# A change to a kernel

A Trainium2 kernel in raw Bass. Each change is traced through the code before it is run; then its result is given, and at the end why.

## The inputs

The reference program's inputs, by name, type and shape:

~~~text
x: float32 [8, 1024, 128]
adj: float32 [1024, 1024]
L0_gnn_W1: float32 [256, 128]
L0_gnn_b1: float32 [256]
L0_gnn_g1: float32 [256]
L0_gnn_be1: float32 [256]
L0_gnn_W2: float32 [128, 256]
L0_gnn_b2: float32 [128]
L0_gnn_g2: float32 [128]
L0_gnn_be2: float32 [128]
L1_gnn_W: float32 [128, 128]
L1_gnn_b_lin: float32 [128]
L1_gnn_b: float32 [128]
L2_gnn_W1: float32 [128, 128]
L2_gnn_b1: float32 [128]
L2_gnn_W2: float32 [128, 128]
L2_gnn_b2: float32 [128]
L3_gnn_W: float32 [128, 128]
L3_gnn_a: float32 [256, 1]
~~~

## The kernel

This version passes the check below. Parts that the changes do not touch are left out, as marked.

~~~python
from contextlib import ExitStack, contextmanager
import concourse.bass as bass
from concourse import mybir
ALU = mybir.AluOpType
ACT = mybir.ActivationFunctionType
F32 = mybir.dt.float32
BF16 = mybir.dt.bfloat16
AX_X = mybir.AxisListType.X
P = 128
N = 1024
NT = N // P
RETIRED = []
@contextmanager
def semaphore(nc, name):
# ... lines 15 to 21 left out
def load_adjacency(nc, S, adj, tag="0"):
    with semaphore(nc, "adj_loaded" + tag) as adj_loaded, nc.Block() as block:
# ... lines 24 to 29 left out
def build_constants(nc, S):
    with semaphore(nc, "filled") as filled, semaphore(nc, "selected") as selected, nc.Block() as block:
# ... lines 32 to 39 left out
            nc.gpsimd.tensor_copy(S["ident16"][:, :], S["ident"][:, :]).then_inc(filled, 1)
            pool.wait_ge(filled, 3)
def clear_reflectors(nc, S):
    with semaphore(nc, "v_cleared") as v_cleared, nc.Block() as block:
# ... lines 44 to 47 left out
def build_laplacian(nc, S, gcn=False):
    A, L, ident = S["adj"], S["L"], S["ident"]
    with ExitStack() as ctx:
        tag = "g" if gcn else "l"
        sem = lambda n: ctx.enter_context(semaphore(nc, tag + n))
        turned = [ctx.enter_context(nc.psum_tensor(f"{tag}lap_turned{k}", [P, 2, 512], F32)) for k in range(2)]
        drow = ctx.enter_context(nc.psum_tensor(tag + "lap_drow", [P, 2, 512], F32))
        st = ctx.enter_context(nc.sbuf_tensor(tag + "lap_stat", [P, 12, NT], F32))
        junk = ctx.enter_context(nc.sbuf_tensor(tag + "lap_junk", [P, N], F32))
        dg = ctx.enter_context(nc.sbuf_tensor(tag + "lap_diag", [P, NT, P], F32))
        rows, cols, diag, deg, root, rinv, tmp, half, pos, dd = (st[:, i, :] for i in range(10))
        tr_done, tr_copied, summed, deg_ready, root_ready, dg_ready, row_ready = map(
            sem, ("lap_tr_done", "lap_tr_copied", "lap_summed", "lap_deg_ready", "lap_root_ready", "lap_dg_ready", "lap_row_ready"))
        chain = sem("lap_chain")
# ... lines 62 to 73 left out
                last = nc.tensor.matmul(drow[:, t // 4, (t % 4) * P:(t % 4) * P + P], S["ones"][:, :], dg[:, t, :],
                                        start=True, stop=True)
# ... lines 76 to 84 left out
        def _(dve):
            n = [0]
            def link(ins):
                n[0] += 1
                ins.then_inc(chain, 1)
                dve.wait_ge(chain, n[0])
# ... lines 91 to 102 left out
            dve.wait_ge(root_ready, 1)
# ... lines 104 to 116 left out
            for t in range(NT):
# ... lines 118 to 122 left out
                link(nc.vector.scalar_tensor_tensor(out=L[:, t, :], in0=L[:, t, :], scalar=half[:, t:t + 1],
                                                    in1=drow[:, :, :].rearrange("p a c -> p (a c)"), op0=ALU.mult, op1=ALU.mult))
                if gcn:
                    continue
                link(nc.vector.scalar_tensor_tensor(out=L[:, t, t * P:(t + 1) * P], in0=ident[:, :], scalar=dd[:, t:t + 1],
                                                    in1=L[:, t, t * P:(t + 1) * P], op0=ALU.mult, op1=ALU.add))
# ... lines 129 to 134 stand in the diff
    with ExitStack() as ctx:
        sem = lambda n: ctx.enter_context(semaphore(nc, "tri_" + n))
# ... lines 137 to 146 stand in the diff
        eS = sb("eS", [P, NB_P]); tauS = sb("tauS", [P, NB_P]); dS = sb("dS", [P, NB_P]); dq = sb("dq", [P, NB_P]); kS = sb("kS", [P, NB_P]); DS = sb("DS", [P, N])
        low = sb("low", [P, P]); half = sb("half", [P, P])
        PTa, PTb = (S["Y"][:, k, :] for k in range(2))
        ybank = ps("y", [P, 512]); rbank = ps("r", [P, 512]); kbank = ps("k", [P, 512]); pbank = ps("p", [P, 512])
        ring = [ps(f"ring{k}", [P, 512]) for k in range(4)]
# ... lines 152 to 164 stand in the diff
        panel_done, saved, window_ready, turned, turned_copied, prod_ready, updated, start_ready, low_ready, last_ready = map(
            sem, ("panel_done", "saved", "window_ready", "turned", "turned_copied", "prod_ready", "updated", "start_ready", "low_ready", "last_ready"))
        block = ctx.enter_context(nc.Block())
        LP = P // NB_P
        bodies = [(0, 0, 1, 1, NB_P), (0, 1, LP - 1, 0, NB_P)] + [(b, 0, LP, 0, NB_P) for b in range(1, NT - 1)] \
# ... lines 170 to 175 stand in the diff
        per_chunks = [len(chunks(bd[0])) if k != last_body else 0 for k, bd in enumerate(bodies)]
        count = [bd[2] for bd in bodies]
        chunks_before = [sum(per_chunks[i] * count[i] for i in range(k)) for k in range(len(bodies))]
        panels_before = [sum(count[:k]) for k in range(len(bodies))]
        xcol = lambda b: A[:, b:NT, XC:XC + 1].rearrange("p t o -> p (t o)")
        vcol = lambda b, s: A[:, b:NT, N + s:N + s + 1].rearrange("p t o -> p (t o)")
        wcol = lambda b, s: A[:, b:NT, N + NB_P + s:N + 3 * NB_P + s + 1:2 * NB_P]
        v_w = lambda b: A[:, b:NT, N:N + 2 * NB_P].rearrange("p t (f s) -> p t f s", f=2)
        w_v = lambda t, s: A[:, t, N + NB_P:N + 3 * NB_P].rearrange("p (f s) -> p f s", f=2)[:, :, 0:s]
        @block.gpsimd
        def _(pool):
            nc.gpsimd.memset(low[:, :], 1.0).then_inc(low_ready, 1)
            nc.gpsimd.memset(Mw[:, :, :], 1.0).then_inc(low_ready, 1)
            nc.gpsimd.memset(half_M[:, :, :], 0.5).then_inc(low_ready, 1)
            nc.gpsimd.memset(Hw[:, :, :], 0.0).then_inc(low_ready, 1)
            nc.gpsimd.memset(half[:, :], 0.5).then_inc(low_ready, 1)
# ... lines 192 to 195 left out
            for k, (b, it0, cnt, s0, s1) in enumerate(bodies):
                T = NT - b
                with pool.Fori(0, cnt) as it:
                    pool.wait_ge(window_ready, it + (panels_before[k] + 1))
                    for s in range(s0, s1):
                        r = s - s0
                        col = BnS[:, s, 0:T] if s else Cw[:, b:NT, 0]
# ... lines 203 to 217 stand in the diff
        @block.tensor
        def _(pe):
            def four(out, lhsT, rhs, start=True, stop=True):
                for g in range(4):
                    last = nc.tensor.matmul(out[32 * g:32 * g + 32, :], lhsT, rhs, start=start, stop=stop)
                return last
            pe.wait_ge(low_ready, 7)
            for k, (b, it0, cnt, s0, s1) in enumerate(bodies):
                T = NT - b
                with pe.Fori(0, cnt) as it:
# ... lines 228 to 230 left out
                    for s in range(s0, s1):
                        r = s - s0
                        hot = Hw[:, s, 0:1].broadcast_to([P, 32])
                        def product(t):
# ... lines 235 to 238 left out
                            if t == T - 1:
                                last.then_inc(mv_ready, 1)
                        if r:
                            pe.wait_ge(x_ready, r)
                        four(pivot(s), hot, A[:, b, XC - 1:XC + 1]).then_inc(pivot_ready, 1)
                        first = T if T <= 2 else 1
                        if not few(T):
                            for t in range(first):
                                product(t)
                        pe.wait_ge(norm_part, r + 1)
                        four(sigma, ones[:, 0:32], part[:, :]).then_inc(norm_ready, 1)
                        if few(T):
                            for t in range(first):
                                product(t)
                        if s:
                            if r:
                                pe.wait_ge(w_ready, r)
                            four(rows(s), hot, w_v(b, s)).then_inc(rows_ready, 1)
                            for t in range(T):
                                last = four(coefs(s), A[:, b + t, XC:XC + 1].broadcast_to([P, 32]), w_v(b + t, s), start=(t == 0), stop=(t == T - 1))
# ... lines 259 to 264 stand in the diff
                            tm = t1 if s else tr[:, 0:NT * 32].rearrange("p (t m) -> p t m", m=32)[:, :, 0]
                            t0 = b if s else 0
                            for t in range(T):
                                last = four(kappa(s), gx[:, b + t:b + t + 1].broadcast_to([P, 32]), tm[:, t0 + t:t0 + t + 1], start=(t == 0), stop=(t == T - 1))
                            last.then_inc(kappa_ready, 1)
                            pe.wait_ge(zh_ready, r + 1)
# ... lines 271 to 283 stand in the diff
                        continue
                    pe.wait_ge(w_ready, s1 - s0)
                    for f in range(2):
                        for t in range(T):
                            last = nc.tensor.transpose(ring[2 * f + t // 4][:, (t % 4) * P:(t % 4) * P + P],
                                                       A[:, b + t, N + NB_P * f:N + NB_P * f + 4 * NB_P], ident[:, :])
# ... lines 290 to 298 left out
            pe.wait_ge(w_ready, S_)
            pe.wait_ge(x_ready, S_)
            four(rows(NB_P - 1), Hw[:, NB_P - 1, 0:1].broadcast_to([P, 32]), w_v(NT - 1, NB_P - 1)).then_inc(rows_ready, 1)
            pe.wait_ge(last_ready, 4)
            four(sigma, ones[:, 0:32], part[:, :]).then_inc(norm_ready, 1)
            for c in range(2):
                last = nc.tensor.matmul(ring[2 + c][:, :], ones[:, :], DS[:, c * 512:(c + 1) * 512], start=True, stop=True)
            last.then_inc(norm_ready, 1)
        @block.scalar
        def _(act):
            act.wait_ge(low_ready, 7)
            for k, (b, it0, cnt, s0, s1) in enumerate(bodies):
                T = NT - b
                with act.Fori(0, cnt) as it:
# ... lines 313 to 317 left out
                    nc.scalar.activation(Hw[:, :, 0], ident[:, bass.ds(r0, NB_P)], ACT.Copy)
                    nc.scalar.activation(hot2[:, :], ident[:, bass.ds(r0, NB_P)], ACT.Copy, scale=0.5)
                    nc.scalar.activation(Mw[:, :, 0], low[:, bass.ds(r0, NB_P)], ACT.Copy)
                    nc.scalar.activation(half_M[:, :, 0], low[:, bass.ds(r0, NB_P)], ACT.Copy, scale=0.5)
                    nc.scalar.activation(Cw[:, b:NT, :], A[:, b:NT, bass.ds(i0, NB_P)], ACT.Copy).then_inc(window_ready, 1)
                    for s in range(s0, s1):
# ... lines 324 to 336 stand in the diff
                    nc.scalar.activation(V[:, b:NT, bass.ds(j0, W)], A[:, b:NT, N + s0:N + s1], ACT.Copy).then_inc(saved, 1)
                    nc.scalar.activation(eB[:, bass.ds(j0, W)], eS[:, s0:s1], ACT.Copy, scale=2.0).then_inc(saved, 1)
                    nc.scalar.activation(hinv[:, bass.ds(j0, W)], tauS[:, s0:s1], ACT.Copy).then_inc(saved, 1)
                    nc.scalar.activation(DS[:, bass.ds(i0 + s0, W)], dS[:, s0:s1], ACT.Copy).then_inc(saved, 1)
# ... lines 341 to 347 left out
        def _(dve):
            V_ = nc.vector
            dve.wait_ge(low_ready, 7)
            V_.memset(tiny[:, :], 1e-30).then_inc(start_ready, 1)
            V_.memset(one_half[:, 0:1], 1.0).then_inc(start_ready, 1)
            V_.memset(one_half[:, 1:2], 0.5).then_inc(start_ready, 1)
# ... lines 354 to 362 left out
            for k, (b, it0, cnt, s0, s1) in enumerate(bodies):
                T = NT - b
                act_t = slice(b, NT)
                with dve.Fori(0, cnt) as it:
                    pn = it + panels_before[k]
                    links = 0
                    def mark(ins):
                        nonlocal links
                        links += 1
                        ins.then_inc(chain, 1)
                        return links
                    def after(m):
                        dve.wait_ge(chain, m)
                    dve.wait_ge(window_ready, pn + 1)
                    def norm(r):
                        if r:
                            dve.wait_ge(x_ready, r)
# ... lines 380 to 386 stand in the diff
                        c3 = lambda a: a[:, b * 2 * NB_P:b * 2 * NB_P + T * 2 * s].rearrange("p (t f s) -> p t f s", f=2, s=s)
                        spread = lambda a: a.rearrange("p (f s) -> p f s", f=2).unsqueeze(1).broadcast_to([P, T, 2, s])
# ... lines 389 to 521 stand in the diff
                    kk = mark(V_.tensor_tensor(eS[:, s0:s1], pair[:, s0:s1, 1], fl[:, s0:s1], ALU.mult))
                    mark(V_.tensor_tensor(dq[:, f0:s1], zS[:, f0:s1, 0], BnS[:, f0:s1, 0], ALU.subtract))
                    if s0 == 0:
                        mark(V_.tensor_tensor(dq[:, 0:1], zS[:, 0, 0:1], Cw[:, b, 0:1], ALU.subtract))
                    kd = mark(V_.tensor_tensor(tauS[:, s0:s1], pair[:, s0:s1, 1], s4[:, s0:s1, 0], ALU.mult))
                    if few(T):
                        kd = mark(V_.tensor_tensor(kS[:, s0:s1], kappas, s4[:, s0:s1, 1], ALU.mult))
                        kappas = kS[:, s0:s1]
                    after(kk)
                    kk = mark(V_.tensor_tensor(eS[:, s0:s1], pivots, eS[:, s0:s1], ALU.subtract))
                    after(kd)
                    V_.scalar_tensor_tensor(out=dS[:, s0:s1], in0=kappas, scalar=2.0, in1=dq[:, s0:s1], op0=ALU.mult, op1=ALU.subtract).then_inc(panel_done, 1)
# ... lines 534 to 536 left out
                    dve.wait_ge(x_ready, s1 - s0)
# ... lines 538 to 544 left out
                    for i, (m, c0, w) in enumerate(chunks(b)):
                        dve.wait_ge(prod_ready, it * per_chunks[k] + (chunks_before[k] + i + 1))
                        a = A[:, b + m, b * P + c0:b * P + c0 + w]
                        V_.tensor_tensor(a, a, ring[i % 4][:, 0:w], ALU.add).then_inc(updated, 1)
                    dve.wait_ge(saved, pn * 4 + 5)
            b = NT - 1
            L_ = NB_P - 1
            c3 = prodb[:, 0:2 * L_].rearrange("p (f s) -> p f s", f=2)
            dve.wait_ge(rows_ready, L_)
            dve.wait_ge(x_ready, L_)
            dve.wait_ge(w_ready, L_)
            dve.wait_ge(saved, 4 * sum(count) + 1)
            V_.tensor_tensor(c3, v_w(b)[:, 0, :, 0:L_], rows(L_).rearrange("p (f s) -> p f s", f=2), ALU.mult).then_inc(last_ready, 1)
            dve.wait_ge(last_ready, 1)
            V_.tensor_reduce(rowsum[:, b:NT], c3, mybir.AxisListType.XY, ALU.add).then_inc(last_ready, 1)
            dve.wait_ge(last_ready, 2)
            V_.tensor_tensor(DS[:, N - 1:N], Cw[:, b, NB_P - 1:NB_P], rowsum[:, b:NT], ALU.add).then_inc(last_ready, 1)
# ... lines 562 to 572 left out
D = 128
GR = NB * NT
def flat(ap):
    return ap.rearrange("p a c -> p (a c)")
def norm_relu(nc, S, tag):
    x, h = S["x"], S["h"]
    with ExitStack() as ctx:
        sem = lambda n: ctx.enter_context(semaphore(nc, f"ln{tag}_" + n))
        sb = lambda n, s: ctx.enter_context(nc.sbuf_tensor(f"ln{tag}_" + n, s, F32))
        tot = sb("tot", [P, GR]); mean = sb("mean", [P, GR]); ss = sb("ss", [P, GR]); var = sb("var", [P, GR])
        root = sb("root", [P, GR]); inv = sb("inv", [P, GR]); sq = sb("sq", [P, 2, NT, D])
        chain, centred, squared, summed, var_ready, root_ready = map(
            sem, ("chain", "centred", "squared", "summed", "var_ready", "root_ready"))
# ... lines 586 to 627 left out
def load_rows(nc, S, x):
    with semaphore(nc, "x_loaded") as x_loaded, nc.Block() as block:
# ... lines 630 to 634 left out
def store_rows(nc, S, out):
    with semaphore(nc, "out_stored") as out_stored, nc.Block() as block:
# ... lines 637 to 641 left out
def gcn_layer(nc, S, prm):
    x, h, aT = S["x"], S["h"], S["aT"]
    F2, CH, NC = 2, 512, 2 * NB
    with ExitStack() as ctx:
        sem = lambda n: ctx.enter_context(semaphore(nc, "gcn_" + n))
        sb = lambda n, s: ctx.enter_context(nc.sbuf_tensor("gcn_" + n, s, F32))
# ... lines 648 to 651 left out
        inv = sb("inv", [P, F2]); sc = sb("sc", [P, F2]); bi = sb("bi", [P, F2])
# ... lines 653 to 786 left out
def attention_layer(nc, S, prm, dot):
    x, h, adj, ident = S["x"], S["h"], S["adj"], S["ident"]
    tag = "dot_" if dot else "gat_"
    T = NT
    with ExitStack() as ctx:
        sem = lambda n: ctx.enter_context(semaphore(nc, tag + n))
        sb = lambda n, s: ctx.enter_context(nc.sbuf_tensor(tag + n, s, F32))
# ... lines 794 to 797 left out
        tiny = sb("tiny", [P, 1]); mx = sb("mx", [P, NT]); nm = sb("nm", [P, NT]); sm = sb("sm", [P, NT]); ri = sb("ri", [P, NT]); s1 = sb("s1", [P, NT]); s2 = sb("s2", [P, N])
# ... lines 799 to 825 left out
        def _(pe):
# ... lines 827 to 829 left out
            with pe.Fori(0, NB) as b:
# ... lines 831 to 849 left out
                def turn(t):
                    pe.wait_ge(ex_ready, b * T + (t + 1))
                    for k in range(2):
                        if t:
                            pe.wait_ge(p_copied, b * (2 * T) + (2 * t - 1 + k))
                        for u in range(4):
                            last = nc.tensor.transpose(psP[k][:, u * P:(u + 1) * P], pr[:, t % 2, (4 * k + u) * P:(4 * k + u + 1) * P], ident[:, :])
                        last.then_inc(p_turned, 1)
# ... lines 858 to 915 left out
        def _(dve):
# ... lines 917 to 921 left out
                V.tensor_scalar(rep[:, :], S["ones"][:, :], cols[:, 1:2], None, ALU.mult).then_inc(rep_ready, 1)
# ... lines 923 to 925 left out
            with dve.Fori(0, NB) as b:
# ... lines 927 to 939 left out
                def process(t):
# ... lines 941 to 950 left out
                    else:
# ... lines 952 to 956 left out
                        V.tensor_tensor_reduce(out=st, in0=m[:, :], in1=adj[:, t, :], scale=1.0, scalar=-3e38, op0=ALU.add, op1=ALU.max,
                                               accum_out=mx[:, t:t + 1]).then_inc(z_read, 1)
# ... lines 959 to 979 left out
        sb = lambda n, s: ctx.enter_context(nc.sbuf_tensor("spec_" + n, s, F32))
# ... lines 981 to 1055 left out
def turn_matrix(nc, S, src, dst, tag):
    with ExitStack() as ctx:
        pst = [ctx.enter_context(nc.psum_tensor(f"{tag}_ps{k}", [P, 2, 512], F32)) for k in range(4)]
        done = ctx.enter_context(semaphore(nc, tag + "_done"))
# ... lines 1060 to 1079 left out
def back_transform(nc, S):
    V_, U = S["V"], S["U"]
    with ExitStack() as ctx:
        sem = lambda n: ctx.enter_context(semaphore(nc, "bt_" + n))
        sb = lambda n, s: ctx.enter_context(nc.sbuf_tensor("bt_" + n, s, F32))
        root = sb("root", [P, N])
# ... lines 1086 to 1089 left out
        rooted, scaled, gram_done, tri_ready, chain, mm, cp, vt_done, vt_copied, c_done, c_copied, u_done, u_sub, sel = (sem(k) for k in names)
# ... lines 1091 to 1199 left out
def eigenvalues(nc, S):
# ... lines 1201 to 1211 left out
    with ExitStack() as ctx:
        sem = lambda n: ctx.enter_context(semaphore(nc, "ev_" + n))
        sb = lambda n, s, d=F32: ctx.enter_context(nc.sbuf_tensor("ev_" + n, s, d))
# ... lines 1215 to 1228 left out
        spread = [ctx.enter_context(nc.psum_tensor(f"ev_spread{k}", [P, 512], F32))[:, 0:ROWS * W] for k in range(4)]
# ... lines 1230 to 1301 left out
        def _(dve):
# ... lines 1303 to 1340 left out
            for q in range(NPASS):
# ... lines 1342 to 1351 left out
                with dve.Fori(0, NG // PACK) as it:
                    k = 0
                    def mark(ins):
                        nonlocal k
                        k += 1
                        ins.then_inc(chain, 1)
                        return k
                    def after(m):
                        dve.wait_ge(chain, m)
                    mark(V.tensor_copy(dG[:, :], dH[:, bass.ds(it * (PACK * GRP), PACK * GRP)]))
                    kk = mark(V.tensor_copy(ne2G[:, :], ne2H[:, bass.ds(it * (PACK * GRP), PACK * GRP)]))
                    ready = [kk, kk]
                    for y in range(PACK):
                        z = y % 2
                        for s in range(GRP):
# ... lines 1367 to 1372 left out
                            for c, h in enumerate(halves):
                                after(ku[c])
                                ins = V.scalar_tensor_tensor(out=seq[:, z, s + 2, h], in0=seq[:, z, s, h], scalar=ne2G[:, i:i + 1], in1=u[:, h],
# ... lines 1376 to 1382 left out
                        for c, h in enumerate(halves):
                            after(ready[c])
                            ins = V.tensor_reduce(mx[:, h], seq[:, z, GRP:GRP + 2, h].rearrange("p s w -> p w s"), AX_X, ALU.max, apply_absolute_value=True)
# ... lines 1386 to 1449 left out
        sb = lambda n, s, d=F32: ctx.enter_context(nc.sbuf_tensor("vec_" + n, s, d))
# ... lines 1451 to 1462 left out
        t1, t2, t3, t4 = (sb(f"t{k}", [P, NT, J]) for k in range(1, 5)); pF = sb("pF", [P, 2, 2, NT]); pB = sb("pB", [P, 2, 2, NT])
# ... lines 1464 to 1469 left out
        chain, tables, gamma_ready, abs_ready, right_ready, right_scaled, z_ready, norm_ready, root_ready, factor_ready, scaled = map(
            sem, ("chain", "tables", "gamma_ready", "abs_ready", "right_ready", "right_scaled", "z_ready", "norm_ready", "root_ready", "factor_ready", "scaled"))
# ... lines 1472 to 1499 left out
            def mark(ins):
                n[0] += 1
                ins.then_inc(chain, 1)
                return n[0]
            def after(m):
                dve.wait_ge(chain, m)
# ... lines 1506 to 1760 left out
        sb = lambda n, s, d=F32: ctx.enter_context(nc.sbuf_tensor(n, s, d))
        mat = lambda n, k=N: nc.sbuf_tensor(n, [P, NT, k], F32)
        S = {"ident": sb("ident", [P, P]), "ident16": sb("ident16", [P, P], BF16), "ones": sb("ones", [P, P]), "deg": sb("deg", [P, NT]),
             "x": sb("x", [P, GR, D])}
# ... lines 1765 to 1838 left out
~~~

## The check

Each version is built for the chip and then run in the instruction-level simulator with its race detector on. The run must end, and the outputs must be finite and agree with the reference within bounds. A version can fail by a data race, a semaphore race, a deadlock, NaN or inf, wrong values, a read of memory that it has not written, or a refusal by the build. The simulator fills memory that was never written with NaN and refuses most reads of bytes that still belong to an earlier tile.

## Change 1, to the kernel above

~~~diff
--- before.py
+++ after.py
@@ -129,6 +129,7 @@
 NB_P = 32
 PADC = 5 * NB_P + 16
 XC = N + 5 * NB_P + 1
+FILL = {6: 8, 5: 10, 4: 8, 3: 10, 2: 12, 1: 12}
 def tridiagonalise(nc, S):
     A, V, ident, ones = S["L"], S["V"], S["ident"], S["ones"]
     dB, eB, hinv = S["dB"], S["eB"], S["hinv"]
@@ -137,10 +138,11 @@
         sb = lambda n, s, d=F32: ctx.enter_context(nc.sbuf_tensor("tri_" + n, s, d))
         ps = lambda n, s: ctx.enter_context(nc.psum_tensor("tri_" + n, s, F32))
         xm = sb("xm", [P, NT]); vm = sb("vm", [P, NT]); x2 = sb("x2", [P, NT]); x3 = sb("x3", [P, NT])
-        gx = sb("gx", [P, NT]); fB = sb("fB", [P, NT]); hm = sb("hm", [P, NT]); Bc = sb("Bc", [P, NT]); vmc = sb("vmc", [P, NT]); zh = sb("zh", [P, NT])
+        gx = sb("gx", [P, NT]); fB = sb("fB", [P, NT]); nB = sb("nB", [P, NT]); Bc = sb("Bc", [P, NT]); sM = sb("sM", [P, NT])
+        Cf = sb("Cf", [P, NT]); vmc = sb("vmc", [P, NT]); zh = sb("zh", [P, NT]); q1 = sb("q1", [P, NT])
         rowsum = sb("rowsum", [P, NT]); corr = sb("corr", [P, NT]); t1 = sb("t1", [P, NT]); qa = sb("qa", [P, NT]); q = sb("q", [P, NT])
-        zS = sb("zS", [P, NB_P, NT]); BnS = sb("BnS", [P, NB_P, NT]); part = sb("part", [P, 1]); kp = sb("kp", [P, 1]); kpc = sb("kpc", [P, 1]); x4 = sb("x4", [P, NT]); flm = sb("flm", [P, 1]); mu = sb("mu", [P, 1]); tiny = sb("tiny", [P, 1])
-        sg = sb("sg", [P, 1]); rt = sb("rt", [P, 1]); sgn2 = sb("sgn2", [P, 1]); aa = sb("aa", [P, 2]); one_half = sb("one_half", [P, 2]); fl = sb("fl", [P, NB_P]); s4 = sb("s4", [P, NB_P, 2])
+        zS = sb("zS", [P, NB_P, NT]); BnS = sb("BnS", [P, NB_P, NT]); part = sb("part", [P, 1]); kp = sb("kp", [P, 1]); mu = sb("mu", [P, 1]); tiny = sb("tiny", [P, 1])
+        sg = sb("sg", [P, 1]); rt = sb("rt", [P, 1]); S2 = sb("S2", [P, 1]); sgn2 = sb("sgn2", [P, 1]); aa = sb("aa", [P, 2]); one_half = sb("one_half", [P, 2]); fl = sb("fl", [P, NB_P]); s4 = sb("s4", [P, NB_P, 2])
         pair = sb("pair", [P, NB_P, 2]); inv = sb("inv", [P, 2])
         prodb = sb("prodb", [P, NT * 2 * NB_P]); prodc = sb("prodc", [P, NT * 2 * NB_P]); tr = sb("tr", [P, NT * 32])
         Cw = sb("Cw", [P, NT, NB_P]); Hw = sb("Hw", [P, NB_P, NT]); Mw = sb("Mw", [P, NB_P, NT]); hot2 = sb("hot2", [P, NB_P]); half_M = sb("half_M", [P, NB_P, NT])
@@ -152,13 +154,13 @@
         y = ybank[:, 0:NT * 32]; rows = lambda s: rbank[:, 0:2 * s]; coefs = lambda s: ring[0][:, 0:2 * s]; sigma = ring[1][:, 0:1]; c_sum = ring[2][:, 0:1]
         pivot = lambda s: pbank[:, 2 * s:2 * s + 2]
         kappa = lambda s: kbank[:, s:s + 1]
-        names = ("x_ready", "norm_part", "norm_ready", "pivot_ready", "root_ready", "rows_ready", "coefs_ready", "mv_ready", "xm_ready", "inv_ready", "c4_ready",
-                 "vm_ready", "vmc_ready", "v_ready", "w_ready", "kappa_part", "corr_part", "gx_ready", "t_ready", "zh_ready", "kappa_ready", "z_ready", "c_ready",
-                 "fl_ready", "Bn_ready", "pool_step", "chain")
+        names = ("x_ready", "norm_part", "norm_ready", "pivot_ready", "root_ready", "rows_ready", "coefs_ready", "mv_ready", "xm_ready", "inv_ready", "s4_ready",
+                 "sM_ready", "vm_ready", "v_ready", "w_ready", "kappa_part", "kappa_ready", "z_ready", "c_ready", "Bn_ready", "pool_step", "chain",
+                 "fl_ready", "Cf_ready", "sum_ready", "gx_ready", "t_ready", "vmc_ready", "zh_ready")
         handles = tuple(sem(n) for n in names)
-        (x_ready, norm_part, norm_ready, pivot_ready, root_ready, rows_ready, coefs_ready, mv_ready, xm_ready, inv_ready, c4_ready,
-         vm_ready, vmc_ready, v_ready, w_ready, kappa_part, corr_part, gx_ready, t_ready, zh_ready, kappa_ready, z_ready, c_ready,
-         fl_ready, Bn_ready, pool_step, chain) = handles
+        (x_ready, norm_part, norm_ready, pivot_ready, root_ready, rows_ready, coefs_ready, mv_ready, xm_ready, inv_ready, s4_ready,
+         sM_ready, vm_ready, v_ready, w_ready, kappa_part, kappa_ready, z_ready, c_ready, Bn_ready, pool_step, chain,
+         fl_ready, Cf_ready, sum_ready, gx_ready, t_ready, vmc_ready, zh_ready) = handles
         numbers = sorted(h.num for h in handles)
         starts = [i for i, v in enumerate(numbers) if i == 0 or numbers[i - 1] != v - 1]
         step_ranges = [range(numbers[i], numbers[j - 1] + 1) for i, j in zip(starts, starts[1:] + [len(numbers)])]
@@ -170,6 +172,7 @@
             + [(NT - 1, 0, LP - 1, 0, NB_P), (NT - 1, LP - 1, 1, 0, NB_P - 1)]
         last_body = len(bodies) - 1
         few = lambda T: T <= 4
+        idle = lambda T: FILL.get(T, 0)
         def chunks(b):
             T = NT - b
             return [(m, c0, min(512, T * P - c0)) for m in range(T) for c0 in range(0, T * P, 512)]
@@ -203,15 +206,19 @@
                         if r:
                             pool.wait_ge(x_ready, r)
                         nc.gpsimd.tensor_tensor(xm[:, b:NT], xcol(b), Mw[:, s, 0:T], ALU.mult).then_inc(xm_ready, 1)
-                        pool.wait_ge(fl_ready, r + 1)
-                        nc.gpsimd.tensor_scalar(flm[:, :], fl[:, s:s + 1], -1.0, None, ALU.add).then_inc(pool_step, 1)
-                        pool.wait_ge(pool_step, 4 * r + 1)
-                        nc.gpsimd.tensor_scalar(hm[:, b:NT], half_M[:, s, 0:T], flm[:, :], None, ALU.mult).then_inc(pool_step, 1)
-                        if s:
-                            pool.wait_ge(Bn_ready, r + 1 if s0 else r)
-                        nc.gpsimd.tensor_scalar(fB[:, b:NT], col, fl[:, s:s + 1], None, ALU.mult).then_inc(pool_step, 1)
-                        pool.wait_ge(pool_step, 4 * r + 2)
-                        nc.gpsimd.tensor_tensor(Bc[:, b:NT], col, hm[:, b:NT], ALU.mult).then_inc(pool_step, 1)
+                        if few(T):
+                            pool.wait_ge(fl_ready, r + 1)
+                            nc.gpsimd.tensor_scalar(Cf[:, b:NT], Cw[:, b:NT, s], fl[:, s:s + 1], None, ALU.mult).then_inc(Cf_ready, 1)
+                            if s:
+                                pool.wait_ge(sum_ready, r + 1 if s0 else r)
+                                nc.gpsimd.tensor_tensor(col, Cw[:, b:NT, s], rowsum[:, b:NT], ALU.add).then_inc(Bn_ready, 1)
+                        else:
+                            pool.wait_ge(Bn_ready, r + 1)
+                            nc.gpsimd.tensor_scalar(fB[:, b:NT], col, fl[:, s:s + 1], None, ALU.mult).then_inc(pool_step, 1)
+                            pool.wait_ge(pool_step, 3 * r + 1)
+                            nc.gpsimd.tensor_tensor(nB[:, b:NT], fB[:, b:NT], col, ALU.subtract).then_inc(pool_step, 1)
+                            pool.wait_ge(pool_step, 3 * r + 2)
+                            nc.gpsimd.tensor_tensor(Bc[:, b:NT], nB[:, b:NT], half_M[:, s, 0:T], ALU.mult).then_inc(pool_step, 1)
                         pool.wait_ge(vm_ready, r + 1)
                         nc.gpsimd.tensor_tensor(A[:, b:NT, N + s:N + s + 4 * NB_P + 1:2 * NB_P], vm[:, b:NT].unsqueeze(2).broadcast_to([P, T, 3]),
                                                 Hw[:, s, 0:T].unsqueeze(2).broadcast_to([P, T, 3]), ALU.add).then_inc(v_ready, 1)
@@ -259,6 +266,8 @@
                             last.then_inc(coefs_ready, 1)
                         for t in range(first, T):
                             product(t)
+                        for _ in range(idle(T)):
+                            nc.tensor.matmul(ring[3][:, 0:P], S["ident16"][:, :], S["ident16"][:, :], start=True, stop=True)
                         if few(T):
                             pe.wait_ge(gx_ready, r + 1)
                             pe.wait_ge(t_ready, r + 1)
@@ -271,13 +280,9 @@
                             for t in range(T):
                                 four(c_sum, gx[:, b + t:b + t + 1].broadcast_to([P, 32]), zh[:, b + t:b + t + 1], start=(t == 0), stop=False)
                         else:
-                            if s:
-                                pe.wait_ge(corr_part, r + 1 if s0 else r)
-                                four(kappa(s), half[:, 0:32], kpc[:, :], stop=False)
-                                four(c_sum, half[:, 0:32], kpc[:, :], stop=False)
                             pe.wait_ge(kappa_part, r + 1)
-                            four(kappa(s), half[:, 0:32], kp[:, :], start=(s == 0)).then_inc(kappa_ready, 1)
-                            four(c_sum, half[:, 0:32], kp[:, :], start=(s == 0), stop=False)
+                            four(kappa(s), half[:, 0:32], kp[:, :]).then_inc(kappa_ready, 1)
+                            four(c_sum, half[:, 0:32], kp[:, :], stop=False)
                         pe.wait_ge(z_ready, r + 1)
                         four(c_sum, hot2[:, s:s + 1].broadcast_to([P, 32]), zS[:, s, 0:1], start=False).then_inc(c_ready, 1)
                     if k == last_body:
@@ -324,13 +329,19 @@
                         r = s - s0
                         act.wait_ge(norm_ready, r + 1)
                         nc.scalar.activation(mu[:, :], sigma, ACT.Sqrt, bias=tiny[:, :]).then_inc(root_ready, 1)
+                        if not few(T):
+                            act.wait_ge(s4_ready, r + 1)
+                            nc.scalar.activation(sM[:, b:NT], half_M[:, s, 0:T], ACT.Copy, scale=s4[:, s, 0:1]).then_inc(sM_ready, 1)
                         act.wait_ge(xm_ready, r + 1)
                         act.wait_ge(inv_ready, r + 1)
                         nc.scalar.activation(vm[:, b:NT], xm[:, b:NT], ACT.Copy, scale=inv[:, 1:2]).then_inc(vm_ready, 1)
                         if few(T):
-                            act.wait_ge(c4_ready, r + 1)
+                            act.wait_ge(s4_ready, r + 1)
                             act.wait_ge(vm_ready, r + 1)
                             nc.scalar.activation(vmc[:, b:NT], vm[:, b:NT], ACT.Copy, scale=s4[:, s, 1:2]).then_inc(vmc_ready, 1)
+                            tm = t1[:, b:NT] if s else tr[:, 0:T * 32].rearrange("p (t m) -> p t m", m=32)[:, :, 0]
+                            act.wait_ge(t_ready, r + 1)
+                            nc.scalar.activation(zh[:, b:NT], tm, ACT.Copy, scale=s4[:, s, 1:2]).then_inc(zh_ready, 1)
                     act.wait_ge(panel_done, pn + 1)
                     W = s1 - s0
                     j0 = i0 + (s0 - 1)
@@ -380,7 +391,8 @@
                         X = xcol(b)
                         V_.tensor_tensor_reduce(out=x2[:, act_t], in0=X, in1=X, scale=1.0, scalar=0.0, op0=ALU.mult, op1=ALU.add,
                                                 accum_out=part[:, 0:1]).then_inc(norm_part, 1)
-                    norm(0)
+                    if few(T):
+                        norm(0)
                     for s in range(s0, s1):
                         r = s - s0
                         X = xcol(b); H_ = Hw[:, s, 0:T]; z = zS[:, s, 0:T]
@@ -389,133 +401,132 @@
                         trc = tr[:, 0:T * 32].rearrange("p (t m) -> p t m", m=32)[:, :, 0]
                         tm = t1[:, act_t] if s else trc
                         f1 = fl[:, s:s + 1]; c4 = s4[:, s, 0:1]; c4h = s4[:, s, 1:2]
-                        pre = r + 1 if s0 else r
-                        done = {}
-                        def sign():
+                        if few(T):
+                            pre = r + 1 if s0 else r
                             dve.wait_ge(pivot_ready, r + 1)
-                            done["sg"] = mark(V_.tensor_scalar(sg[:, :], pivot(s)[:, 1:2], 0.0, -0.5, ALU.is_ge, ALU.add))
-                        def root():
+                            k_sg = mark(V_.tensor_scalar(sg[:, :], pivot(s)[:, 1:2], 0.0, -0.5, ALU.is_ge, ALU.add))
+                            dve.wait_ge(norm_ready, r + 1)
+                            V_.tensor_scalar(f1, pivot(s)[:, 1:2], pivot(s)[:, 1:2], sigma, ALU.mult, ALU.is_lt).then_inc(fl_ready, 1)
+                            after(k_sg)
+                            mark(V_.tensor_scalar(sgn2[:, :], sigma, sg[:, :], None, ALU.mult))
                             dve.wait_ge(root_ready, r + 1)
-                            done["rt"] = mark(V_.reciprocal(rt[:, :], mu[:, :]))
-                            V_.tensor_scalar(f1, pivot(s)[:, 1:2], pivot(s)[:, 1:2], sigma, ALU.mult, ALU.is_lt).then_inc(fl_ready, 1)
-                            after(done["sg"])
-                            mark(V_.tensor_scalar(sgn2[:, :], sigma, sg[:, :], None, ALU.mult))
-                            done["a"] = mark(V_.scalar_tensor_tensor(out=aa[:, :], in0=mu[:, :].broadcast_to([P, 2]), scalar=sg[:, :], in1=pivot(s), op0=ALU.mult, op1=ALU.add))
-                        def pair_():
-                            after(done["a"])
-                            done["pair"] = mark(V_.scalar_tensor_tensor(out=pair[:, s, :], in0=rt[:, :].broadcast_to([P, 2]), scalar=sgn2[:, :], in1=aa[:, :], op0=ALU.mult, op1=ALU.add))
-                        def inverse():
-                            after(done["pair"])
+                            mark(V_.reciprocal(rt[:, :], mu[:, :]))
+                            kk = mark(V_.scalar_tensor_tensor(out=aa[:, :], in0=mu[:, :].broadcast_to([P, 2]), scalar=sg[:, :], in1=pivot(s), op0=ALU.mult, op1=ALU.add))
+                            if s:
+                                dve.wait_ge(rows_ready, pre)
+                                k_b = mark(V_.tensor_tensor(c3(prodb), v_w(b)[:, :, :, 0:s], spread(rows(s)), ALU.mult))
+                            after(kk)
+                            kk = mark(V_.scalar_tensor_tensor(out=pair[:, s, :], in0=rt[:, :].broadcast_to([P, 2]), scalar=sgn2[:, :], in1=aa[:, :], op0=ALU.mult, op1=ALU.add))
+                            if s:
+                                dve.wait_ge(coefs_ready, pre)
+                                k_c = mark(V_.tensor_tensor(c3(prodc), v_w(b)[:, :, :, 0:s], spread(coefs(s)), ALU.mult))
+                                after(k_b)
+                                V_.tensor_reduce(rowsum[:, act_t], c3(prodb), mybir.AxisListType.XY, ALU.add).then_inc(sum_ready, 1)
+                            after(kk)
                             V_.reciprocal(inv[:, :], pair[:, s, :]).then_inc(inv_ready, 1)
-                        def g_x():
-                            dve.wait_ge(inv_ready, r + 1)
-                            V_.scalar_tensor_tensor(out=gx[:, act_t], in0=X, scalar=inv[:, 0:1], in1=H_, op0=ALU.mult, op1=ALU.add).then_inc(gx_ready, 1)
-                        def scale():
-                            dve.wait_ge(inv_ready, r + 1)
-                            dve.wait_ge(fl_ready, r + 1)
-                            V_.scalar_tensor_tensor(out=s4[:, s, :], in0=one_half[:, :], scalar=inv[:, 0:1], in1=f1.broadcast_to([P, 2]), op0=ALU.mult, op1=ALU.mult).then_inc(c4_ready, 1)
-                        def row_products():
-                            dve.wait_ge(rows_ready, pre)
-                            done["pb"] = mark(V_.tensor_tensor(c3(prodb), v_w(b)[:, :, :, 0:s], spread(rows(s)), ALU.mult))
-                        def row_sum():
-                            after(done["pb"])
-                            done["rs"] = mark(V_.tensor_reduce(rowsum[:, act_t], c3(prodb), mybir.AxisListType.XY, ALU.add))
-                        def column():
-                            after(done["rs"])
-                            V_.tensor_tensor(BnS[:, s, 0:T], Cw[:, act_t, s], rowsum[:, act_t], ALU.add).then_inc(Bn_ready, 1)
-                        def coef_products():
-                            dve.wait_ge(coefs_ready, pre)
-                            done["pc"] = mark(V_.tensor_tensor(c3(prodc), v_w(b)[:, :, :, 0:s], spread(coefs(s)), ALU.mult))
-                        def correction():
-                            after(done["pc"])
-                            done["co"] = mark(V_.tensor_reduce(corr[:, act_t], c3(prodc), mybir.AxisListType.XY, ALU.add))
-                        def turn():
+                            if s:
+                                after(k_c)
+                                k_c = mark(V_.tensor_reduce(corr[:, act_t], c3(prodc), mybir.AxisListType.XY, ALU.add))
                             dve.wait_ge(mv_ready, r + 1)
                             ins = V_.transpose(tr[:, 0:T * 32], y[:, 0:T * 32])
                             if s:
-                                done["tr"] = mark(ins)
+                                k_t = mark(ins)
                             else:
                                 ins.then_inc(t_ready, 1)
-                        def total():
-                            after(done["tr"])
-                            V_.tensor_tensor(tm, trc, corr[:, act_t], ALU.add).then_inc(t_ready, 1)
-                        def masked():
+                            dve.wait_ge(inv_ready, r + 1)
+                            V_.scalar_tensor_tensor(out=gx[:, act_t], in0=X, scalar=inv[:, 0:1], in1=H_, op0=ALU.mult, op1=ALU.add).then_inc(gx_ready, 1)
+                            dve.wait_ge(fl_ready, r + 1)
+                            V_.scalar_tensor_tensor(out=s4[:, s, :], in0=one_half[:, :], scalar=inv[:, 0:1], in1=f1.broadcast_to([P, 2]), op0=ALU.mult, op1=ALU.mult).then_inc(s4_ready, 1)
+                            if s:
+                                after(k_t)
+                                V_.tensor_tensor(tm, trc, corr[:, act_t], ALU.add).then_inc(t_ready, 1)
+                                dve.wait_ge(Cf_ready, r + 1)
+                                dve.wait_ge(sum_ready, pre)
+                                k_f = mark(V_.scalar_tensor_tensor(out=fB[:, act_t], in0=rowsum[:, act_t], scalar=f1, in1=Cf[:, act_t], op0=ALU.mult, op1=ALU.add))
+                                after(k_f)
+                                col, colf = BnS[:, s, 0:T], fB[:, act_t]
+                            else:
+                                dve.wait_ge(Cf_ready, r + 1)
+                                col, colf = Cw[:, act_t, 0], Cf[:, act_t]
+                            dve.wait_ge(s4_ready, r + 1)
                             dve.wait_ge(t_ready, r + 1)
-                            done["qa"] = mark(V_.tensor_tensor(qa[:, act_t], tm, (Mw if few(T) else half_M)[:, s, 0:T], ALU.mult))
-                        def z_half():
-                            dve.wait_ge(c4_ready, r + 1)
-                            V_.tensor_scalar(zh[:, act_t], tm, c4h, None, ALU.mult).then_inc(zh_ready, 1)
-                        def z_():
-                            dve.wait_ge(pool_step, 4 * r + 3)
+                            V_.scalar_tensor_tensor(out=z, in0=tm, scalar=c4, in1=colf, op0=ALU.mult, op1=ALU.add).then_inc(z_ready, 1)
+                            if s:
+                                dve.wait_ge(Bn_ready, pre)
+                            dve.wait_ge(z_ready, r + 1)
+                            kk = mark(V_.tensor_tensor(q1[:, act_t], z, col, ALU.subtract))
+                            after(kk)
+                            kk = mark(V_.tensor_tensor(q[:, act_t], q1[:, act_t], half_M[:, s, 0:T], ALU.mult))
+                            dve.wait_ge(vmc_ready, r + 1)
+                            dve.wait_ge(kappa_ready, r + 1)
+                            after(kk)
+                            V_.scalar_tensor_tensor(out=X, in0=vmc[:, act_t], scalar=kappa(s), in1=q[:, act_t], op0=ALU.mult, op1=ALU.subtract).then_inc(x_ready, 1)
+                            if s + 1 < s1:
+                                norm(r + 1)
+                            dve.wait_ge(v_ready, r + 1)
+                            dve.wait_ge(c_ready, r + 1)
+                            V_.scalar_tensor_tensor(out=wcol(b, s), in0=vcol(b, s).unsqueeze(2).broadcast_to([P, T, 2]), scalar=c_sum, in1=z.unsqueeze(2).broadcast_to([P, T, 2]),
+                                                    op0=ALU.mult, op1=ALU.subtract).then_inc(w_ready, 1)
+                        else:
+                            norm(r)
+                            dve.wait_ge(pivot_ready, r + 1)
+                            k_sg = mark(V_.tensor_scalar(sg[:, :], pivot(s)[:, 1:2], 0.0, -0.5, ALU.is_ge, ALU.add))
+                            def turn():
+                                dve.wait_ge(mv_ready, r + 1)
+                                return mark(V_.transpose(tr[:, 0:T * 32], y[:, 0:T * 32]))
+                            dve.wait_ge(root_ready, r + 1)
+                            kk = mark(V_.reciprocal(rt[:, :], mu[:, :]))
+                            ins = V_.tensor_scalar(f1, pivot(s)[:, 1:2], pivot(s)[:, 1:2], sigma, ALU.mult, ALU.is_lt)
+                            if s:
+                                k_fl = mark(ins)
+                                dve.wait_ge(rows_ready, r + 1 if s0 else r)
+                                k_b = mark(V_.tensor_tensor(c3(prodb), v_w(b)[:, :, :, 0:s], spread(rows(s)), ALU.mult))
+                            else:
+                                ins.then_inc(Bn_ready, 1)
+                            after(kk)
+                            kk = mark(V_.scalar_tensor_tensor(out=S2[:, :], in0=rt[:, :], scalar=sigma, in1=mu[:, :], op0=ALU.mult, op1=ALU.add))
+                            if s:
+                                after(k_b)
+                                k_b = mark(V_.tensor_reduce(rowsum[:, act_t], c3(prodb), mybir.AxisListType.XY, ALU.add))
+                            after(kk)
+                            kk = mark(V_.scalar_tensor_tensor(out=pair[:, s, :], in0=S2[:, :].broadcast_to([P, 2]), scalar=sg[:, :], in1=pivot(s), op0=ALU.mult, op1=ALU.add))
+                            if s:
+                                dve.wait_ge(coefs_ready, r + 1 if s0 else r)
+                                k_c = mark(V_.tensor_tensor(c3(prodc), v_w(b)[:, :, :, 0:s], spread(coefs(s)), ALU.mult))
+                            after(kk)
+                            V_.reciprocal(inv[:, :], pair[:, s, :]).then_inc(inv_ready, 1)
+                            if s:
+                                after(k_b)
+                                V_.tensor_tensor(BnS[:, s, 0:T], Cw[:, act_t, s], rowsum[:, act_t], ALU.add).then_inc(Bn_ready, 1)
+                                after(k_c)
+                                k_c = mark(V_.tensor_reduce(corr[:, act_t], c3(prodc), mybir.AxisListType.XY, ALU.add))
+                            dve.wait_ge(inv_ready, r + 1)
+                            if not s:
+                                dve.wait_ge(Bn_ready, r + 1)
+                            V_.tensor_scalar(c4, inv[:, 0:1], f1, None, ALU.mult).then_inc(s4_ready, 1)
+                            k_t = mark(V_.scalar_tensor_tensor(out=gx[:, act_t], in0=X, scalar=inv[:, 0:1], in1=H_, op0=ALU.mult, op1=ALU.add))
+                            k_t = turn()
+                            after(k_t)
+                            if s:
+                                k_t = mark(V_.tensor_tensor(tm, trc, corr[:, act_t], ALU.add))
+                                after(k_t)
+                            dve.wait_ge(s4_ready, r + 1)
+                            V_.scalar_tensor_tensor(out=x3[:, act_t], in0=tm, scalar=c4, in1=gx[:, act_t], op0=ALU.mult, op1=ALU.mult,
+                                                    accum_out=kp[:, 0:1]).then_inc(kappa_part, 1)
+                            dve.wait_ge(sM_ready, r + 1)
+                            kk = mark(V_.tensor_tensor(qa[:, act_t], tm, sM[:, act_t], ALU.mult))
+                            dve.wait_ge(pool_step, 3 * r + 3)
                             V_.scalar_tensor_tensor(out=z, in0=tm, scalar=c4, in1=fB[:, act_t], op0=ALU.mult, op1=ALU.add).then_inc(z_ready, 1)
-                        def q_():
-                            dve.wait_ge(pool_step, 4 * r + 4)
-                            after(done["qa"])
-                            done["q"] = mark(V_.scalar_tensor_tensor(out=q[:, act_t], in0=qa[:, act_t], scalar=c4h if few(T) else c4, in1=Bc[:, act_t], op0=ALU.mult, op1=ALU.add))
-                        sign()
-                        root()
-                        if few(T):
-                            if s:
-                                row_products()
-                            pair_()
-                            if s:
-                                row_sum()
-                                coef_products()
-                            inverse()
-                            if s:
-                                column()
-                                correction()
-                            g_x()
-                            scale()
-                            turn()
-                            if s:
-                                total()
-                            masked()
-                            z_half()
-                            z_()
-                            q_()
-                            dve.wait_ge(vmc_ready, r + 1)
-                        else:
-                            if s:
-                                row_products()
-                            pair_()
-                            if s:
-                                row_sum()
-                                coef_products()
-                            inverse()
-                            if s:
-                                column()
-                                correction()
-                            g_x()
-                            scale()
-                            dve.wait_ge(gx_ready, r + 1)
-                            dve.wait_ge(c4_ready, r + 1)
-                            if s:
-                                after(done["co"])
-                                V_.scalar_tensor_tensor(out=x4[:, act_t], in0=corr[:, act_t], scalar=c4, in1=gx[:, act_t], op0=ALU.mult, op1=ALU.mult,
-                                                        accum_out=kpc[:, 0:1]).then_inc(corr_part, 1)
-                            turn()
-                            if s:
-                                after(done["tr"])
-                            else:
-                                dve.wait_ge(t_ready, r + 1)
-                            V_.scalar_tensor_tensor(out=x3[:, act_t], in0=trc, scalar=c4, in1=gx[:, act_t], op0=ALU.mult, op1=ALU.mult,
-                                                    accum_out=kp[:, 0:1]).then_inc(kappa_part, 1)
-                            if s:
-                                total()
-                            masked()
-                            z_()
-                            q_()
+                            after(kk)
+                            kk = mark(V_.tensor_tensor(q[:, act_t], qa[:, act_t], Bc[:, act_t], ALU.add))
                             dve.wait_ge(vm_ready, r + 1)
-                        dve.wait_ge(kappa_ready, r + 1)
-                        after(done["q"])
-                        V_.scalar_tensor_tensor(out=X, in0=(vmc if few(T) else vm)[:, act_t], scalar=kappa(s), in1=q[:, act_t], op0=ALU.mult, op1=ALU.subtract).then_inc(x_ready, 1)
-                        if s + 1 < s1:
-                            norm(r + 1)
-                        dve.wait_ge(v_ready, r + 1)
-                        dve.wait_ge(c_ready, r + 1)
-                        V_.scalar_tensor_tensor(out=wcol(b, s), in0=vcol(b, s).unsqueeze(2).broadcast_to([P, T, 2]), scalar=c_sum, in1=z.unsqueeze(2).broadcast_to([P, T, 2]),
-                                                op0=ALU.mult, op1=ALU.subtract).then_inc(w_ready, 1)
+                            dve.wait_ge(kappa_ready, r + 1)
+                            after(kk)
+                            V_.scalar_tensor_tensor(out=X, in0=vm[:, act_t], scalar=kappa(s), in1=q[:, act_t], op0=ALU.mult, op1=ALU.subtract).then_inc(x_ready, 1)
+                            dve.wait_ge(v_ready, r + 1)
+                            dve.wait_ge(c_ready, r + 1)
+                            V_.scalar_tensor_tensor(out=wcol(b, s), in0=vcol(b, s).unsqueeze(2).broadcast_to([P, T, 2]), scalar=c_sum, in1=z.unsqueeze(2).broadcast_to([P, T, 2]),
+                                                    op0=ALU.mult, op1=ALU.subtract).then_inc(w_ready, 1)
                     kappas = kbank[:, s0:s1]
                     pivots = pbank[:, 2 * s0:2 * s1].rearrange("p (s o) -> p s o", o=2)[:, :, 1]
                     f0 = max(s0, 1)
~~~

### Trace

1. Hunks in diff order.
- `FILL` and `idle(T)`: filler counts for T = 6..1.
- SBUF: `hm, kpc, x4, flm` go; `nB, sM, Cf, q1, S2` come, each [P, NT] or [P, 1].
- Semaphores: `c4_ready, corr_part` go; `s4_ready, sM_ready, Cf_ready, sum_ready` come, so 27 names become 29, all in `handles`.
- Pool: for T<=4 it makes `Cf` and column `BnS[:, s]`; for T>4 it makes `fB`, `nB`, `Bc` with three `pool_step` increments.
- PE: filler bf16 matmuls into `ring[3][:, 0:P]`; the `kpc` matmuls go.
- ACT: `sM` for T>4; `zh` for T<=4.
- DVE: the step body is rewritten in two branches.

2. Semaphore names. The tuple of names and the unpacking agree item by item: 11, then `sM_ready` to `chain` (11), then `fl_ready` to `zh_ready` (7). `step_ranges` is derived from the actual numbers, so reordering is harmless. The clearing lines are left out.

3. Do the counts fit at both values of s0? Body 0 has s0=1, T=8, s=1..31, r=0..30.
- Every step increments `Bn_ready` once on `BnS`, and Pool waits r+1.
- For s0=0, T>4, the flag instruction increments `Bn_ready` at s=0 and `BnS` does so afterwards; at s=31 that makes 32 = r+1.
- For T<=4, s0 is always 0. `sum_ready` and Pool's `Bn_ready` grow from s=1, and the waits use r: 1 at s=1, 31 at s=31.
- `pool_step` is 3 per step in T>4: waits 3r+1, 3r+2, 3r+3. At r=31 these are 94, 95, 96. It closes.

4. T>4, DVE, step s=1 of a normal panel. Marks: sg 1, rt 2, fl 3, prodb 4, S2 5, rowsum 6, pair 7, prodc 8, corr 9, gx 10, transpose 11, tm 12, qa 13, q 14.
- S2 reads `rt` after `after(2)` and `mu` through `root_ready`.
- pair reads S2 after 5, and that also covers sg.
- `BnS` reads rowsum after 6.
- c4 reads `f1` (3, covered) and `inv` through `inv_ready`.
- tm reads corr (9) after 11.
- x3 reads gx (10), tm after 12, and c4 after `s4_ready`.
- q reads qa after 13 and Bc through `pool_step` 3r+3.
At s=0 the flag is not in the chain, but `dve.wait_ge(Bn_ready, r + 1)` stands before c4. No same-engine read is left uncovered.

5. T<=4, DVE, s=1. sg 1, sgn2 2, rt 3, aa 4, prodb 5, pair 6, prodc 7, corr 8, transpose 9, fB 10, q1 11, q 12.
- pair follows `after(4)`, which covers sgn2 and rt.
- rowsum follows `after(5)` and signals `sum_ready`; fB waits for it and `Cf_ready`.
- z follows `after(k_f)`, `s4_ready` and `t_ready`.
- q1 waits `z_ready` and Pool's `Bn_ready`.
At s=0 colf is `Cf` after `Cf_ready`, and col is `Cw` after the window.

6. Same values? Before: q = half_M·(tm·c4 + col·(fl−1)). The T<=4 branch gives q1 = z − col = tm·c4 + col·fl − col, then times `half_M`. The T>4 branch gives tm·(half_M·c4) + (fB − col)·half_M. For pair, (rt·sigma + mu)·sg + pivot equals rt·(sigma·sg) + mu·sg + pivot. Also fB = rowsum·fl + Cw·fl. For kappa, one sum over full tm replaces corr plus trc parts, both with `half`. All agree up to rounding.

7. Is an unwritten cell read? T>4 no longer writes `s4[:, s, 1]`. Its readers are `vmc`, `zh` and `kS`, all under `few(T)`. ACT's `sM` and `tauS` use index 0. `BnS[:, s, 0:T]` for T<=4 comes from Pool before the wait, and `dq` reads after it. `gx` is written in both branches.

8. Write after read across engines.
- `Cf`: Pool rewrites after the next `fl_ready`, while DVE has already passed `after(k_f)` or the `z_ready` wait.
- `rowsum`: Pool's read ends before `Bn_ready`, on which DVE waits in the same step.
- `zh`: PE reads before `c_ready`; DVE waits for that before the next step's `t_ready`.
- `tr`/`t1` read by ACT: PE's `zh_ready` wait precedes `c_ready`, so DVE's next transpose is later.
- `fB` in T>4: `z_ready` to PE to `c_ready` to DVE precedes the next `Bn_ready`.
- `sM`: qa has been waited for before q.
- `half_M` is now read by ACT, which wrote its column 0. `norm_ready` descends from `window_ready`, carried by a later ACT instruction, and the ACT queue is strict FIFO.

9. Deadlock? T>4: ACT does root, waits s4, sM, then vm. DVE issues c4 after inv and after `pivot_ready`, `root_ready`, rows and coefs, none of which need vm of this step. PE issues coefs before `kappa_part`. Pool's `Bn_ready` wait precedes `vm_ready` and is met before vm is needed. T<=4: ACT waits s4, then vm, then `t_ready`; DVE issues gx, s4 and t before waiting for `vmc_ready`. PE needs gx, t, then zh, then z. DVE issues z before waiting for kappa. `norm(r)` moved to the step start in T>4: it now follows the previous step's w, whose waits for `v_ready` and `c_ready` do not need the new `norm_part`, so no cycle.

10. Fillers into bank `ring[3]`. Do they strike live data? Within a step the live banks are ring[0] coefs, ring[1] sigma, ring[2] c_sum, and y, r, k, p; ring[3] holds nothing. Across panels DVE adds `ring[i % 4]` before `norm_part` of the new panel, and PE waits `norm_part` before the fillers. Later transposes and products into ring[3] are PE writes in program order, and the last one uses `start=True`. `S["ident16"]` is filled in an earlier block (`filled` waited to 3). Output is 128 fp32 columns, one bank. Legal.

11. Sigma in T<=4. Before, DVE read sigma after `root_ready`, that is after ACT's Sqrt. Now `dve.wait_ge(norm_ready, r + 1)` precedes the flag and sgn2 reads of `ring[1]`, while ACT's Sqrt on the same `sigma` starts on the same increment. Both are reads, so no value is at stake in an ordering sense and PE's write is complete. The Trainium skill's PSUM page says two engines reading one bank and quadrant at once raise a collision on the chip, reads included. Thus a hardware hazard is real. The printed check is a simulator with a race detector; a read against a read is not a data race in the usual sense, and nothing printed settles whether bank conflicts of two reads count. This stays open as the main risk.

12. Operand legality. `S2` has SBUF in0 and in1 with a PSUM pointer scalar; pair has one PSUM tensor, `pivot(s)`. The PSUM page exempts pointer scalars from the single-PSUM-input rule. Pool's new operands are all SBUF. ACT's scale pointers are [P, 1] SBUF. Growth is a few hundred bytes per partition at most, so no space sum is needed.

13. Panel end: clears. New increments: `Cf_ready` and `sM_ready` are awaited by DVE itself; `sum_ready` and `s4_ready` are also awaited by an engine (Pool, ACT) whose later increment reaches DVE before `panel_done` or `w_ready`. ACT's wait on `t_ready` is followed by `zh_ready`, awaited by PE before `c_ready`. No dangling wait appears.

14. Weighing. Counts, order, values and initialisation all close. The riskiest new access is the concurrent read of `sigma` by ACT and DVE in step 11; for data order it is closed by both engines' `norm_ready` wait, which orders the PE write, and by the later `root_ready` wait. A flagged bank conflict is the only plausible failure. The forecast is a pass.

Verdict before the run: it passes the check (chance of passing: 77 in 100).

### Result

The version failed with a data race.

~~~text
PsumBankConflict: PSUM bank conflict (core 0): Activation READ(tri_ring1) and the earlier DVE READ(tri_ring1) both use PSUM bank 5, partitions 0-31, and nothing orders them: the earlier instruction is DVE instruction #12869 and engine Activation is only synchronized with DVE instructions through #12867.
Prior Instruction I-41220 : DVE TensorScalarPtr wait:S[tri_norm_ready]>=1 out=[dt.float32@tri_fl_set:[[32, 128], [1, 1]]] in=[dt.float32@tri_p_set+1:[[512, 128], [1, 1]], dt.float32@tri_p_set+1:[[512, 128], [1, 1]], dt.float32@tri_ring1_set:[[512, 128], [1, 1]]] op0=AluOpType.mult reverse0=False op1=AluOpType.is_lt reverse1=False apply_transpose=False is_tensor_scalar_addr=False is_scalar_tensor_tensor=False is_tensor_tensor_scan=False negate_second_output=False  update:S[tri_fl_ready]++1
Current Instruction I-31654 : ACT Activation wait:S[tri_norm_ready]>=1 out=[dt.float32@tri_mu_set:[[1, 128], [1, 1]]] in=[dt.float32@tri_ring1_set:[[512, 128], [1, 1]], dt.float32@tri_tiny_set:[[1, 128], [1, 1]], 1, 0] func=ActivationFunctionType.Sqrt  update:S[tri_root_ready]++1
~~~

## Trying a fix

Step 11 found it: DVE #12869, writing `tri_fl` and updating `tri_fl_ready`, and ACT's Sqrt into `tri_mu` both read `tri_ring1` after `tri_norm_ready`>=1. DVE must wait for `root_ready` before the flag and `sgn2`; the T>4 branch already does.

~~~diff
--- before.py
+++ after.py
@@ -406,9 +406,8 @@
                             dve.wait_ge(pivot_ready, r + 1)
                             k_sg = mark(V_.tensor_scalar(sg[:, :], pivot(s)[:, 1:2], 0.0, -0.5, ALU.is_ge, ALU.add))
-                            dve.wait_ge(norm_ready, r + 1)
+                            dve.wait_ge(root_ready, r + 1)
                             V_.tensor_scalar(f1, pivot(s)[:, 1:2], pivot(s)[:, 1:2], sigma, ALU.mult, ALU.is_lt).then_inc(fl_ready, 1)
                             after(k_sg)
                             mark(V_.tensor_scalar(sgn2[:, :], sigma, sg[:, :], None, ALU.mult))
-                            dve.wait_ge(root_ready, r + 1)
                             mark(V_.reciprocal(rt[:, :], mu[:, :]))
                             kk = mark(V_.scalar_tensor_tensor(out=aa[:, :], in0=mu[:, :].broadcast_to([P, 2]), scalar=sg[:, :], in1=pivot(s), op0=ALU.mult, op1=ALU.add))
~~~

`root_ready` is incremented when the Sqrt completes, so both DVE reads of `sigma` now follow it, and PE's write through ACT's own wait. The next Sqrt follows `norm_part`, which DVE issues after waiting for the flag and `sgn2`. The Sqrt needs nothing that the flag makes, so no cycle arises, and no count changes. The remaining risk is a second fault in the rewritten T<=4 steps or in the filler matmuls, which the first stop may have hidden. Chance of passing: 88 in 100.

The patched version passed the check.

The run confirms that the bank conflict is gone and that nothing else in the rewritten steps or the filler matmuls stops the check; the version was not run on a chip. The patch cures the fault: the later `root_ready` wait moves up, with no added wait. It gives up the overlap of the flag and `sgn2` with ACT's Sqrt. In the T>4 branch the second `sigma` read, also after `root_ready`, is `S2`, not `sgn2`.

## Why change 1 failed

Two engines that read one PSUM bank and quadrant need an order between them, even when neither writes. The rule is in the message and in the Trainium skill's PSUM page.

Before the change, `root()` supplied it: its wait for `root_ready`, which ACT raises when the Sqrt is complete, stood before both DVE reads of `sigma`.

The fault could strike on a chip: that page reports ScalarE and VectorE reads colliding, with status 1004 and mostly wrong data for the colliding readers. Whether these two short reads overlap on a given run is a matter of timing, which was not tested.

The trace in hindsight. Step 11 reached the exact pair and the right page, then discounted it: "a read against a read is not a data race in the usual sense". It left open whether the checker counts a bank conflict of two reads, and step 14 then forecast a pass. The page says that reads against reads are included. The step is false where it says that "no value is at stake in an ordering sense": colliding reads can return wrong data. The printed `dve.wait_ge(norm_ready, r + 1)` beside ACT's identical wait, with `root_ready` awaited only later, was enough to forecast the failure.

Step 14 is false where it calls the access closed by "the later `root_ready` wait": a wait after both reads orders neither of them against the Sqrt. Its claim that the order closes falls with it. The patched version puts that same wait before them.

A smaller slip: steps 4 and 5 number the chain marks of s=1 from 1, but where s0=0 the marks of s=0 come first, since `links` runs on through the panel. The numbers are relative to the step, and the verdict does not turn on them. The 27 and 29 names of step 1 recount correctly.

To carry over. When a change moves one engine's PSUM access ahead of a wait on another engine's completion, check whether that other engine reads or writes the same bank and quadrant. Two accesses to one bank and quadrant by different engines with no order between them are a bank conflict, even when both are reads. A wait for the other engine's completion placed after the access does not order the two.
